# A small extra matmul after each accumulation step in the last-layer gathers

A Trainium2 kernel in raw Bass, reviewed for correctness before it was run.

## The reference

~~~python
import numpy as np
import jax
import jax.numpy as jnp
def _softmax(x, axis=-1):
    return jax.nn.softmax(x, axis=axis)
def _gelu(x):
    return jax.nn.gelu(x, approximate=True)
def _silu(x):
    return jax.nn.silu(x)
def _sigmoid(x):
    return jax.nn.sigmoid(x)
def _layernorm(x, axis=-1, eps=1e-05):
    m = jnp.mean(x, axis=axis, keepdims=True)
    v = jnp.var(x, axis=axis, keepdims=True)
    return (x - m) / jnp.sqrt(v + eps)
def _scatter_add(tgt, idx, src, axis=0):
    return tgt.at[idx].add(src)
def _segment_sum(src, seg, n):
    return jax.ops.segment_sum(src, seg, n)
kernel_name = 'mk_gnn_resnorm_d4_gnn_r16_710817'
def setup_inputs(seed: int=0):
    np.random.seed(seed)
    _w = jnp.asarray
    def _rec_inputs():
        import jax
        import jax.numpy as jnp
        _gk = jax.random.key(seed)
        x = -0.0002117 + 1 * jax.random.normal(jax.random.fold_in(_gk, 1), (6250, 256), jnp.float32)
        _s = jax.random.randint(jax.random.fold_in(_gk, 2), (50000,), 0, 6250, jnp.int32)
        _d = jax.random.randint(jax.random.fold_in(_gk, 3), (50000,), 0, 6250, jnp.int32)
        _loop = jnp.arange(6250, dtype=jnp.int32)
        src = jnp.concatenate([_s, _d, _loop])
        dst = jnp.concatenate([_d, _s, _loop])
        _o = jnp.argsort(dst, stable=True)
        src = src[_o]
        dst = dst[_o]
        edge_attr_128 = 9.41057e-06 + 1 * jax.random.normal(jax.random.fold_in(_gk, 11), (106250, 128), jnp.float32)
        edge_weight1 = jax.random.uniform(jax.random.fold_in(_gk, 14), (106250, 1), jnp.float32, 0.0, 1)
        node_vec1 = jax.random.uniform(jax.random.fold_in(_gk, 15), (6250, 1), jnp.float32, 0.0, 0.999973)
        node_vec1_n2 = jax.random.uniform(jax.random.fold_in(_gk, 16), (6250, 1), jnp.float32, 0.0, 0.999973)
        return (x, src, dst, edge_attr_128, edge_weight1, node_vec1, node_vec1_n2)
    x, src, dst, edge_attr_128, edge_weight1, node_vec1, node_vec1_n2 = _rec_inputs()
    def _L0_gnn_setup():
        import jax, jax.numpy as jnp
        import numpy as np
        N = 6250
        D = 256
        E = 18750
        BN_EPS = 1e-05
        def _batchnorm(x, gamma, beta):
            mean = jnp.mean(x, axis=0)
            var = jnp.var(x, axis=0)
            return (x - mean) * jax.lax.rsqrt(var + BN_EPS) * gamma + beta
        key = jax.random.key(seed)
        ks = jax.random.split(key, 8)
        h = jax.random.normal(ks[0], (N, D), dtype=jnp.float32)
        edge_index = jax.random.randint(ks[1], (2, E), 0, N, dtype=jnp.int64)
        W1 = jax.random.normal(ks[2], (D, 2 * D), dtype=jnp.float32) / np.sqrt(D)
        b1 = jnp.zeros((2 * D,), dtype=jnp.float32)
        g1 = jnp.ones((2 * D,), dtype=jnp.float32)
        bt1 = jnp.zeros((2 * D,), dtype=jnp.float32)
        W2 = jax.random.normal(ks[3], (2 * D, D), dtype=jnp.float32) / np.sqrt(2 * D)
        b2 = jnp.zeros((D,), dtype=jnp.float32)
        g2 = jnp.ones((D,), dtype=jnp.float32)
        bt2 = jnp.zeros((D,), dtype=jnp.float32)
        eps_gin = jnp.zeros((), dtype=jnp.float32)
        return {'h': h, 'edge_index': edge_index, 'W1': W1, 'b1': b1, 'g1': g1, 'bt1': bt1, 'W2': W2, 'b2': b2, 'g2': g2, 'bt2': bt2, 'eps_gin': eps_gin}
    _L0_gnn_all = _L0_gnn_setup()
    _L0_gnn_in = {k: v for k, v in _L0_gnn_all.items() if k in ('W1', 'b1', 'g1', 'bt1', 'W2', 'b2', 'g2', 'bt2', 'eps_gin')}
    del _L0_gnn_all
    def _L1_gnn_setup():
        import jax, jax.numpy as jnp
        import numpy as np
        BS = 512
        EMBED = 256
        NHEAD = 8
        HDIM = EMBED // NHEAD
        E = BS * BS
        def _xavier(key, shape):
            lim = float(np.sqrt(6.0 / (shape[0] + shape[1])))
            return jax.random.uniform(key, shape, jnp.float32, -lim, lim)
        key = jax.random.key(seed)
        ks = jax.random.split(key, 6)
        feats = jax.random.normal(ks[0], (BS, EMBED), jnp.float32)
        dst = jnp.repeat(jnp.arange(BS), BS)
        src = jnp.tile(jnp.arange(BS), BS)
        edge_index = jnp.stack([src, dst], axis=1).astype(jnp.int32)
        edge_attr = jnp.zeros((E, 1), jnp.float32)
        return {'feats': feats, 'edge_index': edge_index, 'edge_attr': edge_attr, 'Wq': _xavier(ks[1], (EMBED, EMBED)), 'bq': jnp.zeros((EMBED,), jnp.float32), 'Wk': _xavier(ks[2], (EMBED, EMBED)), 'bk': jnp.zeros((EMBED,), jnp.float32), 'Wv': _xavier(ks[3], (EMBED, EMBED)), 'bv': jnp.zeros((EMBED,), jnp.float32), 'Wo': _xavier(ks[4], (EMBED, EMBED)), 'bo': jnp.zeros((EMBED,), jnp.float32)}
    _L1_gnn_all = _L1_gnn_setup()
    _L1_gnn_in = {k: v for k, v in _L1_gnn_all.items() if k in ('Wq', 'bq', 'Wk', 'bk', 'Wv', 'bv', 'Wo', 'bo')}
    del _L1_gnn_all
    def _L2_gnn_setup():
        import jax, jax.numpy as jnp
        import numpy as np
        NUM_NODES = 3125
        NUM_EDGES = 100000
        NODE_DIM = 256
        EDGE_DIM = 128
        MAX_IN_DEGREE = 512
        MAX_OUT_DEGREE = 512
        key = jax.random.key(seed)
        ks = jax.random.split(key, 12)
        x = jax.random.normal(ks[0], (NUM_NODES, NODE_DIM), dtype=jnp.float32)
        edge_index = jax.random.randint(ks[1], (2, NUM_EDGES), 0, NUM_NODES, dtype=jnp.int64 if jax.config.read('jax_enable_x64') else jnp.int32)
        edge_attr = jax.random.normal(ks[2], (NUM_EDGES, EDGE_DIM), dtype=jnp.float32)
        voronoi_values = jax.random.uniform(ks[3], (NUM_NODES, 1), dtype=jnp.float32)
        centralities = jax.random.uniform(ks[4], (NUM_NODES, 1), dtype=jnp.float32)
        z_in = jax.random.normal(ks[5], (MAX_IN_DEGREE, NODE_DIM), dtype=jnp.float32)
        z_out = jax.random.normal(ks[6], (MAX_OUT_DEGREE, NODE_DIM), dtype=jnp.float32)
        W_cent = jax.random.normal(ks[7], (1, NODE_DIM), dtype=jnp.float32) * 0.5
        b_cent = jnp.zeros((NODE_DIM,), dtype=jnp.float32)
        W_vor = jax.random.normal(ks[8], (1, NODE_DIM), dtype=jnp.float32) * 0.5
        b_vor = jnp.zeros((NODE_DIM,), dtype=jnp.float32)
        W_sum = jax.random.normal(ks[9], (EDGE_DIM, NODE_DIM), dtype=jnp.float32) * (1.0 / np.sqrt(EDGE_DIM))
        b_sum = jnp.zeros((NODE_DIM,), dtype=jnp.float32)
        return {'x': x, 'edge_index': edge_index, 'edge_attr': edge_attr, 'voronoi_values': voronoi_values, 'centralities': centralities, 'z_in': z_in, 'z_out': z_out, 'W_cent': W_cent, 'b_cent': b_cent, 'W_vor': W_vor, 'b_vor': b_vor, 'W_sum': W_sum, 'b_sum': b_sum}
    _L2_gnn_all = _L2_gnn_setup()
    _L2_gnn_in = {k: v for k, v in _L2_gnn_all.items() if k in ('z_in', 'z_out', 'W_cent', 'b_cent', 'W_vor', 'b_vor', 'W_sum', 'b_sum')}
    del _L2_gnn_all
    def _L3_gnn_setup():
        import jax, jax.numpy as jnp
        import numpy as np
        N = 3125
        DIM = 256
        E = 50000
        def _srgnn_conv(x, W, b, src, dst, num_nodes):
            xl = x @ W.T + b
            msgs = xl[src]
            agg = jax.ops.segment_sum(msgs, dst, num_segments=num_nodes)
            cnt = jax.ops.segment_sum(jnp.ones((src.shape[0],), x.dtype), dst, num_segments=num_nodes)
            return agg / jnp.maximum(cnt, 1.0)[:, None]
        key = jax.random.key(seed)
        ks = jax.random.split(key, 11)
        stdv = 1.0 / np.sqrt(DIM)
        u = lambda k, shape: jax.random.uniform(k, shape, jnp.float32, -stdv, stdv)
        hidden = jax.random.normal(ks[0], (N, DIM), jnp.float32)
        edge_index = jax.random.randint(ks[1], (2, E), 0, N, jnp.int64)
        return {'hidden': hidden, 'edge_index': edge_index, 'W_in': u(ks[2], (DIM, DIM)), 'b_in': u(ks[3], (DIM,)), 'W_out': u(ks[4], (DIM, DIM)), 'b_out': u(ks[5], (DIM,)), 'W_ih': u(ks[6], (3 * DIM, 2 * DIM)), 'b_ih': u(ks[7], (3 * DIM,)), 'W_hh': u(ks[8], (3 * DIM, DIM)), 'b_hh': u(ks[9], (3 * DIM,))}
    _L3_gnn_all = _L3_gnn_setup()
    _L3_gnn_in = {k: v for k, v in _L3_gnn_all.items() if k in ('W_in', 'b_in', 'W_out', 'b_out', 'W_ih', 'b_ih', 'W_hh', 'b_hh')}
    del _L3_gnn_all
    return {'x': x, 'src': src, 'dst': dst, 'edge_attr_128': edge_attr_128, 'edge_weight1': edge_weight1, 'node_vec1': node_vec1, 'node_vec1_n2': node_vec1_n2, 'L0_gnn_W1': _L0_gnn_in['W1'], 'L0_gnn_b1': _L0_gnn_in['b1'], 'L0_gnn_g1': _L0_gnn_in['g1'], 'L0_gnn_bt1': _L0_gnn_in['bt1'], 'L0_gnn_W2': _L0_gnn_in['W2'], 'L0_gnn_b2': _L0_gnn_in['b2'], 'L0_gnn_g2': _L0_gnn_in['g2'], 'L0_gnn_bt2': _L0_gnn_in['bt2'], 'L0_gnn_eps_gin': _L0_gnn_in['eps_gin'], 'L1_gnn_Wq': _L1_gnn_in['Wq'], 'L1_gnn_bq': _L1_gnn_in['bq'], 'L1_gnn_Wk': _L1_gnn_in['Wk'], 'L1_gnn_bk': _L1_gnn_in['bk'], 'L1_gnn_Wv': _L1_gnn_in['Wv'], 'L1_gnn_bv': _L1_gnn_in['bv'], 'L1_gnn_Wo': _L1_gnn_in['Wo'], 'L1_gnn_bo': _L1_gnn_in['bo'], 'L2_gnn_z_in': _L2_gnn_in['z_in'], 'L2_gnn_z_out': _L2_gnn_in['z_out'], 'L2_gnn_W_cent': _L2_gnn_in['W_cent'], 'L2_gnn_b_cent': _L2_gnn_in['b_cent'], 'L2_gnn_W_vor': _L2_gnn_in['W_vor'], 'L2_gnn_b_vor': _L2_gnn_in['b_vor'], 'L2_gnn_W_sum': _L2_gnn_in['W_sum'], 'L2_gnn_b_sum': _L2_gnn_in['b_sum'], 'L3_gnn_W_in': _L3_gnn_in['W_in'], 'L3_gnn_b_in': _L3_gnn_in['b_in'], 'L3_gnn_W_out': _L3_gnn_in['W_out'], 'L3_gnn_b_out': _L3_gnn_in['b_out'], 'L3_gnn_W_ih': _L3_gnn_in['W_ih'], 'L3_gnn_b_ih': _L3_gnn_in['b_ih'], 'L3_gnn_W_hh': _L3_gnn_in['W_hh'], 'L3_gnn_b_hh': _L3_gnn_in['b_hh']}
def reference(x, src, dst, edge_attr_128, edge_weight1, node_vec1, node_vec1_n2, L0_gnn_W1, L0_gnn_b1, L0_gnn_g1, L0_gnn_bt1, L0_gnn_W2, L0_gnn_b2, L0_gnn_g2, L0_gnn_bt2, L0_gnn_eps_gin, L1_gnn_Wq, L1_gnn_bq, L1_gnn_Wk, L1_gnn_bk, L1_gnn_Wv, L1_gnn_bv, L1_gnn_Wo, L1_gnn_bo, L2_gnn_z_in, L2_gnn_z_out, L2_gnn_W_cent, L2_gnn_b_cent, L2_gnn_W_vor, L2_gnn_b_vor, L2_gnn_W_sum, L2_gnn_b_sum, L3_gnn_W_in, L3_gnn_b_in, L3_gnn_W_out, L3_gnn_b_out, L3_gnn_W_ih, L3_gnn_b_ih, L3_gnn_W_hh, L3_gnn_b_hh):
    import jax
    import jax.numpy as jnp
    def _L0_gnn_ref(h, edge_index, W1, b1, g1, bt1, W2, b2, g2, bt2, eps_gin):
        import jax, jax.numpy as jnp
        import numpy as np
        N = 6250
        D = 256
        E = 18750
        BN_EPS = 1e-05
        def _batchnorm(x, gamma, beta):
            mean = jnp.mean(x, axis=0)
            var = jnp.var(x, axis=0)
            return (x - mean) * jax.lax.rsqrt(var + BN_EPS) * gamma + beta
        src, dst = (edge_index[0], edge_index[1])
        agg = jax.ops.segment_sum(h[src], dst, num_segments=N)
        z = (1.0 + eps_gin) * h + agg
        t = jnp.dot(z, W1) + b1
        t = jax.nn.relu(_batchnorm(t, g1, bt1))
        conv_out = jnp.dot(t, W2) + b2
        out = jax.nn.relu(_batchnorm(conv_out + h, g2, bt2))
        return out
    def _L1_gnn_ref(feats, edge_index, edge_attr, Wq, bq, Wk, bk, Wv, bv, Wo, bo):
        import jax, jax.numpy as jnp
        import numpy as np
        BS = 512
        EMBED = 256
        NHEAD = 8
        HDIM = EMBED // NHEAD
        E = BS * BS
        def _xavier(key, shape):
            lim = float(np.sqrt(6.0 / (shape[0] + shape[1])))
            return jax.random.uniform(key, shape, jnp.float32, -lim, lim)
        bs = feats.shape[0]
        scale = 1.0 / np.sqrt(HDIM)
        q = (feats @ Wq.T + bq).reshape(bs, NHEAD, HDIM).transpose(1, 0, 2)
        k = (feats @ Wk.T + bk).reshape(bs, NHEAD, HDIM).transpose(1, 0, 2)
        v = (feats @ Wv.T + bv).reshape(bs, NHEAD, HDIM).transpose(1, 0, 2)
        r, c = (edge_index[:, 0], edge_index[:, 1])
        qe = q[:, c, :]
        ke = k[:, r, :]
        ve = v[:, r, :]
        sim = jnp.einsum('hed,hed->eh', qe, ke) * scale
        m = jax.ops.segment_max(sim, c, num_segments=bs)
        p = jnp.exp(sim - m[c])
        s = jax.ops.segment_sum(p, c, num_segments=bs)
        attn = p / s[c]
        out_e = attn.T[..., None] * ve
        out_e = out_e.transpose(1, 0, 2).reshape(-1, NHEAD * HDIM)
        agg = jax.ops.segment_sum(out_e, c, num_segments=bs)
        return agg @ Wo.T + bo
    def _L2_gnn_ref(x, edge_index, edge_attr, voronoi_values, centralities, z_in, z_out, W_cent, b_cent, W_vor, b_vor, W_sum, b_sum):
        import jax, jax.numpy as jnp
        import numpy as np
        NUM_NODES = 3125
        NUM_EDGES = 100000
        NODE_DIM = 256
        EDGE_DIM = 128
        MAX_IN_DEGREE = 512
        MAX_OUT_DEGREE = 512
        num_nodes = x.shape[0]
        src = edge_index[0]
        dst = edge_index[1]
        ones = jnp.ones_like(src, dtype=jnp.int32)
        in_deg = jnp.minimum(jax.ops.segment_sum(ones, dst, num_segments=num_nodes), MAX_IN_DEGREE - 1)
        out_deg = jnp.minimum(jax.ops.segment_sum(ones, src, num_segments=num_nodes), MAX_OUT_DEGREE - 1)
        edge_proj = edge_attr @ W_sum + b_sum
        sum3d = jax.ops.segment_sum(edge_proj, src, num_segments=num_nodes)
        cent_term = jax.nn.sigmoid(centralities @ W_cent + b_cent)
        vor_term = jax.nn.sigmoid(voronoi_values @ W_vor + b_vor)
        return x + z_in[in_deg] + z_out[out_deg] + cent_term + vor_term + sum3d
    def _L3_gnn_ref(hidden, edge_index, W_in, b_in, W_out, b_out, W_ih, b_ih, W_hh, b_hh):
        import jax, jax.numpy as jnp
        import numpy as np
        N = 3125
        DIM = 256
        E = 50000
        def _srgnn_conv(x, W, b, src, dst, num_nodes):
            xl = x @ W.T + b
            msgs = xl[src]
            agg = jax.ops.segment_sum(msgs, dst, num_segments=num_nodes)
            cnt = jax.ops.segment_sum(jnp.ones((src.shape[0],), x.dtype), dst, num_segments=num_nodes)
            return agg / jnp.maximum(cnt, 1.0)[:, None]
        src, dst = (edge_index[0], edge_index[1])
        n = hidden.shape[0]
        input_in = _srgnn_conv(hidden, W_in, b_in, src, dst, n)
        input_out = _srgnn_conv(hidden, W_out, b_out, dst, src, n)
        inputs = jnp.concatenate([input_in, input_out], axis=-1)
        gi = inputs @ W_ih.T + b_ih
        gh = hidden @ W_hh.T + b_hh
        i_r, i_i, i_n = jnp.split(gi, 3, axis=-1)
        h_r, h_i, h_n = jnp.split(gh, 3, axis=-1)
        reset_gate = jax.nn.sigmoid(i_r + h_r)
        input_gate = jax.nn.sigmoid(i_i + h_i)
        new_gate = jnp.tanh(i_n + reset_gate * h_n)
        return (1.0 - input_gate) * hidden + input_gate * new_gate
    edge_index = jnp.stack([src, dst])
    edge_index_t = jnp.stack([src, dst], axis=1)
    x = _layernorm(x + _L0_gnn_ref(x, edge_index, L0_gnn_W1, L0_gnn_b1, L0_gnn_g1, L0_gnn_bt1, L0_gnn_W2, L0_gnn_b2, L0_gnn_g2, L0_gnn_bt2, L0_gnn_eps_gin), axis=-1)
    x = _layernorm(x + _L1_gnn_ref(x, edge_index_t, edge_weight1, L1_gnn_Wq, L1_gnn_bq, L1_gnn_Wk, L1_gnn_bk, L1_gnn_Wv, L1_gnn_bv, L1_gnn_Wo, L1_gnn_bo), axis=-1)
    x = _layernorm(x + _L2_gnn_ref(x, edge_index, edge_attr_128, node_vec1, node_vec1_n2, L2_gnn_z_in, L2_gnn_z_out, L2_gnn_W_cent, L2_gnn_b_cent, L2_gnn_W_vor, L2_gnn_b_vor, L2_gnn_W_sum, L2_gnn_b_sum), axis=-1)
    x = _layernorm(x + _L3_gnn_ref(x, edge_index, L3_gnn_W_in, L3_gnn_b_in, L3_gnn_W_out, L3_gnn_b_out, L3_gnn_W_ih, L3_gnn_b_ih, L3_gnn_W_hh, L3_gnn_b_hh), axis=-1)
    return x
_drawn_inputs = setup_inputs
def setup_inputs(seed=0):
    import zlib
    import numpy as np
    out = dict(_drawn_inputs(seed))
    spreads = {'L0_gnn_b1': (0.0, 2.0),
     'L0_gnn_g1': (1.0, 0.6),
     'L0_gnn_bt1': (0.0, 0.8),
     'L0_gnn_b2': (0.0, 2.0),
     'L0_gnn_g2': (1.0, 0.2),
     'L0_gnn_bt2': (0.0, 0.354),
     'L1_gnn_bq': (0.0, 0.733),
     'L1_gnn_bk': (0.0, 2.0),
     'L1_gnn_bv': (0.0, 0.1),
     'L1_gnn_bo': (0.0, 0.1),
     'L2_gnn_b_cent': (0.0, 2.0),
     'L2_gnn_b_vor': (0.0, 2.0),
     'L2_gnn_b_sum': (0.0, 0.1)}
    factors = {'node_vec1': 8.0,
     'node_vec1_n2': 8.0,
     'L2_gnn_W_cent': 3.894,
     'L2_gnn_W_vor': 4.192,
     'L3_gnn_b_in': 8.0,
     'L3_gnn_b_out': 7.585,
     'L3_gnn_b_ih': 4.763,
     'L3_gnn_b_hh': 7.011}
    for name, (base, spread) in spreads.items():
        noise = np.random.default_rng([zlib.crc32(name.encode()), seed]).standard_normal(out[name].shape)
        drawn = base * np.exp(spread * noise) if base else spread * noise
        out[name] = jnp.asarray(drawn.astype(out[name].dtype))
    for name, factor in factors.items():
        out[name] = (out[name] * factor).astype(out[name].dtype)
    return out
~~~

## The kernel before

This version passed the check below.

Parts that the change does not touch are left out, as marked.

~~~python
import numpy as np
import concourse.bass as bass
from concourse import mybir
from contextlib import ExitStack
F32 = mybir.dt.float32
BF16 = mybir.dt.bfloat16
I32 = mybir.dt.int32
ALU = mybir.AluOpType
ACT = mybir.ActivationFunctionType
AX = mybir.AxisListType
P = 128
N, D, E, EA = 6250, 256, 106250, 128
HID = 2 * D
HEADS, HD = 8, 32
SCALE = 1.0 / float(np.sqrt(HD))
EPS = 1e-5
NW = -(-N // P)
NPAD = NW * P
TAIL = N - (NW - 1) * P
NC = -(-E // P) + 1
U = 16
IT = -(-(NC - 1 + NW - 1) // U)
STEPS = IT * U
ROWS = -(-STEPS // P) * P
RT = ROWS // P
HALF = U // 2
QUAD = 4
BEHIND = 8
AW = D + HEADS
GROUPS = P // HEADS
GS = STEPS // GROUPS
SCAN = GS * P
PAD_DST = 1 << 20
BIG = 1e30
LOW = -1e37
PLACES = 4
BANKS = 4
BANK = 512
NODE_BITS = 63
STEP_BITS = 1023
HERE = NODE_BITS - 1
KEY = 2.0 ** 110
OCT = 8
OCTS = NC // OCT
BIN_OCTS = STEPS // OCT
EW = EA + 1
ER = EA + 2
HALF_MLP = 12
MLP_OCTS = 2 * HALF_MLP
PROJECT_OCTS = MLP_OCTS + (NW - 1) // OCT
EARLY_OCTS = PROJECT_OCTS + 3
WS_PACE = 12
DEGMAX = 511
assert (NW - 1 - 4) % 4 == 0
assert NW <= NODE_BITS and STEPS + 1 <= STEP_BITS
assert NC % OCT == 0 and STEPS % OCT == 0 and OCTS % 2 == 0
assert NC % U == 0 and NODE_BITS % U == U - 1
assert STEPS % GROUPS == 0 and STEPS >= NC - 1 + NW - 1 + 0
class Kit:
    pass
def sbuf(nc, ctx, name, shape, dt=F32):
    return ctx.enter_context(nc.sbuf_tensor(name, shape, dt))
class Arena:
    def __init__(self, region):
        self.region, self.at = region, 0
    def take(self, shape, dt=F32):
        words = int(np.prod(shape[1:])) * (2 if dt == BF16 else 4)
        words = -(-words // 4)
        part = self.region[0:shape[0], self.at:self.at + words]
        self.at += words
        assert self.at <= self.region.shape[1], (self.at, self.region.shape)
        if dt != F32:
            part = part.bitcast(dt)
        if len(shape) == 3:
            part = part.rearrange("p (a b) -> p a b", a=shape[1])
        if len(shape) == 4:
            part = part.rearrange("p (a b c) -> p a b c", a=shape[1], b=shape[2])
        return part
def psum(nc, ctx, name, shape, dt=F32):
    return ctx.enter_context(nc.psum_tensor(name, shape, dt))
def sems(nc, k, *names):
    new = [nc.alloc_semaphore(n) for n in names]
    k.stage_sems += new
    return new
def end_stage(nc, k):
    nc.clear_and_free_semaphores(k.stage_sems)
    k.stage_sems = []
    nc.all_engine_barrier()
def load_steps(nc, engine, row, it):
    return nc.values_load_multi_w_load_instructions(
        row[0:1, bass.ds(it * U, U)], engines=[engine.engine], min_val=1, max_val=NW,
        skip_runtime_bounds_check_because="the tables hold one more than a block of nodes")[1]
def load_ends(nc, engine, ends):
    groups = [nc.values_load_multi_w_load_instructions(
        ends[0:1, lo:lo + U], engines=[engine.engine], min_val=1, max_val=STEPS + 1,
        skip_runtime_bounds_check_because="the tables hold one more than a count of steps")[1]
        for lo in range(0, NW - 1, U)]
    return [end for group in groups for end in group] + [STEPS + 1]
def load_lasts(nc, engine, row, group):
    return nc.values_load_multi_w_load_instructions(
        row[0:1, bass.ds(group * U, U)], engines=[engine.engine], min_val=2, max_val=STEPS + 1,
        skip_runtime_bounds_check_because="the row holds two more than a number of a step")[1]
def relay_chunk(nc, sp, lasts, row, c, s_row, row0, s_here, s_sum, s_used):
    sp.wait_ge(s_row[c % U], row0 + 16 * (c // U + 1))
    sp.sem_inc(s_here, 1)
    if c >= BEHIND:
        lasts = relay_used(nc, sp, lasts, row, c - BEHIND, s_sum, s_used)
    return lasts
def relay_used(nc, sp, lasts, row, c, s_sum, s_used):
    if c % U == 0:
        lasts = load_lasts(nc, sp, row, c // U)
    sp.wait_ge(s_sum, lasts[c % U] & STEP_BITS)
    sp.sem_inc(s_used, 1)
    return lasts
def chunk_ready(pe, s, block, s_here):
    pe.wait_ge(s_here, ((block * NODE_BITS) & NODE_BITS) + s)
def slot_of(s, block, width):
    return (((block * NODE_BITS) & NODE_BITS) + (s + 1)) % U * width
def bank_of(block, width):
    return bass.ds((block % BANKS) * BANK, width)
def clear_banks(pe, k, sums, zeros, s_sum, s_free):
    for b in range(BANKS):
        pe.matmul(sums[:, b * BANK:(b + 1) * BANK], zeros[:, 0:P], zeros[:, :], start=True, stop=True)
    pe.sem_inc(s_free, BANKS)
    pe.sem_inc(s_sum, 1)
def take_banks(act, k, ends, sums, width, place, s_sum, s_taken, s_free, turn=0):
    for w in range(NW):
        at = (w + 1 + turn) % BANKS * BANK
        act.wait_ge(s_sum, (ends[w] & STEP_BITS) + turn * STEPS)
        act.copy(place(w), sums[:, at:at + width]).then_inc(s_taken, 1)
        act.wait_ge(s_taken, turn * NW + w + 1)
        act.copy(sums[:, at:at + width], k.zero[:, 0:1].to_broadcast([P, width])).then_inc(s_free, 1)
def compare(dve, k, out, rows, columns):
    if rows is None:
        rows = k.iota_row[:, :].unsqueeze(1).to_broadcast([P, QUAD, P])
    return dve.tensor_tensor(out, rows, columns.unsqueeze(2).to_broadcast([P, QUAD, P]), ALU.is_equal)
def step_tables(nc, k, dst_rows, src_rows, x_rows):
    with ExitStack() as ctx:
        room = Arena(k.big[:, :])
        last_i = room.take([1, NC], I32)
        last_f = room.take([1, NC])
        limit = room.take([NW - 1, 1])
        wnum = room.take([NW - 1, 1])
        ahead = room.take([NW - 1, NC])
        count = room.take([NW - 1, 1])
        ends = room.take([NW - 1, 1])
        step_no = room.take([NW - 1, ROWS])
        ended = room.take([NW - 1, ROWS])
        step_col = room.take([P, RT])
        win_col = room.take([P, RT])
        base_col = room.take([P, RT])
        chunk_f = room.take([P, RT])
        chunk_i = room.take([P, RT], I32)
        dst_i = room.take([P, RT, P], I32)
        src_i = room.take([P, RT, P], I32)
        dst_f = room.take([P, RT, P])
        src_f = room.take([P, RT, P])
        key_f = room.take([P, RT, P])
        low_key = room.take([1, 1])
        place = room.take([P, RT, P], BF16)
        last_ps = psum(nc, ctx, "last_ps", [NW - 1, 2, 512])
        wrow_ps = psum(nc, ctx, "wrow_ps", [1, 2, 512])
        wcol_ps = psum(nc, ctx, "wcol_ps", [P, RT])
        ends_ps = psum(nc, ctx, "ends_ps", [1, NW - 1])
        turn_ps = [psum(nc, ctx, f"turn_ps{i}", [P, P]) for i in range(2)]
        (s_last, s_x, s_const, s_ident, s_lastf, s_lastb, s_count, s_ended, s_wps, s_chunk, s_gat, s_rel, s_rows,
         s_turn, s_tab, s_dve, s_place, s_lasts) = sems(
            nc, k, "t_last", "t_x", "t_const", "t_ident", "t_lastf", "t_lastb", "t_count", "t_ended", "t_wps",
            "t_chunk", "t_gat", "t_rel", "t_rows", "t_turn", "t_tab", "t_dve", "t_place", "t_lasts")
        HB, HR = NC // 2, ROWS // 2
        block = ctx.enter_context(nc.Block())
        @block.sync
        def _(sp):
            sp.dma_start(last_i[:, :], dst_rows[:, P - 1:P].rearrange("c o -> o c"),
                         allow_slow_non_contiguous=True).then_inc(s_last, 16)
            sp.dma_start(k.X, x_rows.rearrange("(w p) d -> p w d", p=P)).then_inc(s_x, 16)
            sp.dma_start(k.src_p, k.src_rows).then_inc(s_x, 16)
            sp.wait_ge(s_rel, 3 * RT)
            sp.dma_start(k.key_row[P:].rearrange("(t p e) -> p t e", p=P, e=P), key_f[:, :, :]).then_inc(s_rows, 16)
            sp.dma_start(k.key_row[P - 1:P].rearrange("(a b) -> a b", a=1), low_key[:, :]).then_inc(s_rows, 16)
            sp.dma_start(k.place_row.rearrange("(t p e) -> p t e", p=P, e=P), place).then_inc(s_rows, 16)
            sp.wait_ge(s_rows, 48)
            sp.wait_ge(s_x, 32)
        @block.gpsimd
        def _(pool):
            iota = lambda out, pattern, base, mult: pool.iota(
                out, pattern, base=base, channel_multiplier=mult, allow_small_or_imprecise_dtypes=True)
            pool.memset(k.ident[:, :], 0.0).then_inc(s_ident, 1)
            pool.memset(k.ones[:, :], 1.0).then_inc(s_const, 1)
            pool.memset(k.eps[:, :], EPS)
            pool.memset(low_key[:, :], -5.0 * KEY).then_inc(s_const, 1)
            iota(limit[:, :], [[0, 1]], P, P).then_inc(s_const, 1)
            iota(wnum[:, :], [[0, 1]], 0, 1).then_inc(s_const, 1)
            iota(step_no[:, :], [[1, ROWS]], 0, 0).then_inc(s_const, 1)
            iota(step_col[:, :], [[P, RT]], 0, 1).then_inc(s_const, 1)
            iota(k.iota_row[:, :], [[1, P]], 0, 0).then_inc(s_const, 1)
            pool.memset(k.zero[:, :], 0.0).then_inc(s_const, 1)
            iota(k.step_row, [[1, ROWS]], 0, 0).then_inc(s_const, 1)
            iota(k.iota_col[:, :], [[0, 1]], 0, 1)
            pool.wait_ge(s_ident, 1)
            pool.affine_select(out=k.ident[:, :], in_=k.ident[:, :], compare_op=ALU.not_equal, fill=1.0, base=0,
                               pattern=[[-1, P]], channel_multiplier=1).then_inc(s_ident, 1)
            pool.wait_ge(s_const, 1)
            pool.affine_select(out=k.above[:, :], in_=k.ones[:, :], compare_op=ALU.is_gt, fill=0.0, base=0,
                               pattern=[[1, P]], channel_multiplier=-1).then_inc(s_const, 1)
            pool.wait_ge(s_chunk, 1)
            for t in range(RT):
                for table, rows in ((dst_i, dst_rows), (src_i, src_rows)):
                    pool.indirect_dma_start(table[:, t, :], None, rows,
                                            bass.IndirectOffsetOnAxis(ap=chunk_i[:, t:t + 1], axis=0)).then_inc(s_gat, 16)
            pool.wait_ge(s_gat, 32 * RT)
        @block.tensor
        def _(pe):
            pe.wait_ge(s_const, 10)
            pe.wait_ge(s_lastf, 1)
            for h in range(2):
                pe.matmul(last_ps[:, h, 0:HB], k.ones[0:1, 0:NW - 1], last_f[:, h * HB:(h + 1) * HB],
                          start=True, stop=True).then_inc(s_lastb, 1)
            pe.wait_ge(s_ended, 1)
            for h in range(2):
                pe.matmul(wrow_ps[:, h, 0:HR], k.ones[0:NW - 1, 0:1], ended[:, h * HR:(h + 1) * HR],
                          start=True, stop=True).then_inc(s_wps, 1)
            for t in range(RT):
                pe.matmul(wcol_ps[:, t:t + 1], ended[:, t * P:(t + 1) * P], k.ones[0:NW - 1, 0:1],
                          start=True, stop=True).then_inc(s_wps, 1)
            for h in range(2):
                pe.matmul(last_ps[0:1, h, 0:HB], k.ones[0:NW - 1, 0:1], ahead[:, h * HB:(h + 1) * HB],
                          start=True, stop=True).then_inc(s_lasts, 1)
            pe.wait_ge(s_ident, 2)
            pe.matmul(ends_ps[:, :], ends, k.ident[0:NW - 1, 0:NW - 1], start=True, stop=True).then_inc(s_wps, 1)
            for t in range(RT):
                for n, rows in enumerate((dst_f, src_f)):
# ... lines 233 to 283 left out
BIN_HOTS = 6
BIN_WIDE = 4
def bin_positions(nc, k, ctx, room):
    hot = room.take([P, BIN_HOTS, OCT, NW], BF16)
    above = room.take([P, P], BF16)
    ones = room.take([P, 2], BF16)
    taken = room.take([P, OCT, NW])
    fill = k.staging[:, 0, :, :]
# ... lines 292 to 311 left out
    COUNT_AT, LINE_AT, PLACE_AT = 4, 424, 448
# ... lines 313 to 320 left out
    def tensor(pe):
        pe.wait_ge(s_key, 2)
        def count_bins(g):
            pe.wait_ge(s_hot, g + 1)
            for j in range(OCT):
                c = g * OCT + j
                ins = pe.matmul(counts[0:NW, c * 2 // NC, c % (NC // 2):c % (NC // 2) + 1], hot[:, g % BIN_HOTS, j, :],
                                ones[:, 0:1], start=True, stop=True)
            ins.then_inc(s_counted, 1)
        def first_chunks():
            pe.wait_ge(s_line, 5)
            pe.matmul(spread[0][0:NW, 0:1], k.above[0:NW, 0:NW], chunks, start=True, stop=True).then_inc(s_start, 1)
        def windows():
            pe.wait_ge(s_line, 9)
            pe.matmul(spread[1][0:1, 0:NW - 1], end[0:NW - 1, 0:1], k.ident[0:NW - 1, 0:NW - 1], start=True,
                      stop=True).then_inc(s_wins, 1)
            for h in range(2):
                pe.matmul(counts[:, h, 0:ROWS // 2], k.ones[0:NW - 1, :], begun[:, h * ROWS // 2:(h + 1) * ROWS // 2],
                          start=True, stop=True).then_inc(s_wins, 1)
        def rank(g):
            pe.wait_ge(s_hot, OCTS + g + 1)
# ... lines 342 to 345 left out
            out = ranks[g % len(ranks)]
            pe.matmul(out[:, 0:OCT * NW], above, hot[:, g % BIN_HOTS, :, :].rearrange("p r w -> p (r w)"), start=True, stop=False)
            pe.wait_ge(s_wide, g + 1)
            pe.matmul(out[:, 0:OCT * NW], k.ones[0:NW, :], wide[:, g % BIN_WIDE, :, :].rearrange("v r w -> v (r w)"),
                      start=False, stop=True).then_inc(s_spread, 1)
        def step(s):
            if COUNT_AT + 2 <= s < COUNT_AT + 2 + 4 * OCTS and s % 4 == 2:
# ... lines 353 to 360 left out
    def vector(dve):
        dve.memset(fill[:, :, :], 0.0).then_inc(s_fill, 1)
        dve.wait_ge(s_fill, 1)
        dve.memset(fill[:, :, 0:1].bitcast(I32), PAD_DST).then_inc(s_fill, 2)
        dve.memset(ones[:, :], 1.0).then_inc(s_key, 1)
        dve.tensor_copy(above[:, :], k.above[:, :]).then_inc(s_key, 1)
        dve.tensor_scalar(bin_i, k.src_p, 7, None, ALU.logical_shift_right).then_inc(s_row, 1)
# ... lines 368 to 450 left out
FIRST_RING = 24
FIRST_HOTS = 24
FIRST_LEAD = 4
def first_gather(nc, k, table):
    width = D + 1
    with ExitStack() as ctx:
        room = Arena(k.side)
        ring = room.take([P, FIRST_RING, D + 1])
        onehot = room.take([P, FIRST_HOTS, P])
        zeros = k.staging[0:1, 1, :, :].rearrange("o r d -> o (r d)")[:, 0:BANK]
        sums = psum(nc, ctx, "l0_sums", [P, BANKS * BANK])
        s_zero, s_hot, s_sum, s_taken, s_free = sems(nc, k, *(f"l0_{n}" for n in (
            "zero", "hot", "sum", "taken", "free")))
# ... lines 464 to 481 left out
        def _(act):
            take_banks(act, k, load_ends(nc, act, k.ends), sums, width, lambda w: k.acc[:, sum_window(w, width)],
                       s_sum, s_taken, s_free)
        @block.tensor
        def _(pe):
            beside = work.tensor(pe)
            pe.wait_ge(s_zero, 2)
            clear_banks(pe, k, sums, zeros, s_sum, s_free)
            for s in range(STEPS):
                u = s % U
# ... lines 492 to 496 left out
                pe.wait_ge(s_free, node[u] & NODE_BITS)
                pe.matmul(sums[:, bank_of(node[u], width)], onehot[:, s % FIRST_HOTS, :],
                          ring[:, s % FIRST_RING, 0:width],
                          start=False, stop=True, skip_group_check=True).then_inc(s_sum, 1)
                beside(s)
        @block.vector
# ... lines 503 to 543 left out
def gin_mlp(nc, k, a):
    with ExitStack() as ctx:
# ... lines 546 to 575 left out
        with nc.Block() as block:
            @block.sync
            def _(sp):
# ... lines 579 to 585 left out
                for n, name in enumerate(("L0_gnn_b1", "L0_gnn_g1", "L0_gnn_bt1")):
                    sp.dma_start(cols[:, n, :], a[name].rearrange("o (c p) -> p (o c)", p=P),
                                 allow_slow_non_contiguous=True).then_inc(s_cols, 16)
                def send(w, slot, nodes):
                    sp.wait_ge(s_both, w + 1)
# ... lines 591 to 699 left out
        with nc.Block() as block:
# ... lines 701 to 773 left out
            def _(pe):
# ... lines 775 to 784 left out
                pe.wait_ge(s_tot, 2 * NW + 2)
                pe.matmul(tot_ps[:, :], k.ones[:, 0:1], total.rearrange("p a d -> p (a d)"), start=True, stop=True).then_inc(s_all, 1)
                pe.wait_ge(s_row, 8)
                pe.matmul(bc_ps[:, :], k.ones[0:1, :], row[:, 2:4, :].rearrange("o a d -> o (a d)"),
                          start=True, stop=True).then_inc(s_bc, 1)
def gin_close_and_project(nc, k, a):
    with ExitStack() as ctx:
# ... lines 792 to 907 left out
def edge_scores(nc, k):
    with ExitStack() as ctx:
# ... lines 910 to 935 left out
        def _(sp):
            sp.sem_inc(s_stored, U)
            LAG = 4
# ... lines 939 to 957 left out
        def _(pe):
            def widen(q):
# ... lines 960 to 963 left out
                pe.matmul(pps[q % 2][:, :], one_row, places[:, it % 2, part * QUAD * P:(part + 1) * QUAD * P],
                          start=True, stop=True).then_inc(s_wide, 1)
            pe.wait_ge(s_one, 1)
            pe.sem_inc(s_q, 4)
            widen(0)
            widen(1)
            for it in range(0, IT):
                block_at = load_steps(nc, pe, k.win, it)
                for u in range(U):
# ... lines 973 to 978 left out
                    pe.matmul(qps[u % 4][:, 0:D], onehot[:, u % HALF, :], query[:, bass.ds(block_at[u] * D, D)],
                              start=True, stop=True).then_inc(s_q, 1)
        @block.vector
        def _(dve):
# ... lines 983 to 1025 left out
def softmax_weights(nc, k):
    T = 5
    STEPS_OF_SCAN = (9, 17)
    with ExitStack() as ctx:
# ... lines 1030 to 1059 left out
        def _(sp):
            sp.dma_start(key[:, 0:SCAN], keys(-1, slice(0, SCAN))).then_inc(s_key, 16)
            sp.dma_start(key[:, SCAN:], keys(1, slice(SCAN - 2, SCAN)),
                         allow_slow_non_contiguous=True).then_inc(s_key, 16)
            for g in range(PROJECT_OCTS + 1, EARLY_OCTS + 2):
                load_oct(sp, k, g)
# ... lines 1066 to 1082 left out
        def _(pe):
# ... lines 1084 to 1090 left out
            def edges(n):
# ... lines 1092 to 1094 left out
                pe.wait_ge(s_col, n + 1)
                pe.matmul(cps[:, n:n + 1], row_in[:, :], k.ones[0:1, 0:1], start=True, stop=True).then_inc(s_row, 1)
            turn(0)
            edges(0)
# ... lines 1099 to 1166 left out
def weighted_sums(nc, k):
    with ExitStack() as ctx:
# ... lines 1169 to 1171 left out
        onehot = room.take([P, HALF, P])
        zeros = room.take([1, BANK])
        sums = psum(nc, ctx, "ws_sums", [P, BANKS * BANK])
        s_zeros, s_hot, s_weight, s_side, s_sum, s_taken, s_free = sems(
            nc, k, *(f"ws_{n}" for n in ("zeros", "hot", "weight", "side", "sum", "taken", "free")))
# ... lines 1177 to 1190 left out
        def _(act):
            take_banks(act, k, load_ends(nc, act, k.ends), sums, AW, lambda w: k.acc[:, sum_window(w, AW)],
                       s_sum, s_taken, s_free)
        @block.gpsimd
# ... lines 1195 to 1200 left out
        def _(pe):
            pe.wait_ge(s_zeros, 1)
            clear_banks(pe, k, sums, zeros, s_sum, s_free)
            for s in range(STEPS):
                if s % U == 0:
# ... lines 1206 to 1210 left out
                pe.wait_ge(s_free, node[s % U] & NODE_BITS)
                pe.matmul(sums[:, bank_of(node[s % U], AW)], onehot[:, s % HALF, :], weighted[:, s % HALF, :],
                          start=False, stop=True, skip_group_check=True).then_inc(s_sum, 1)
        @block.vector
        def _(dve):
# ... lines 1216 to 1234 left out
TURN = 17
DIVIDE_AT, TURN_AT, TURNED_AT, PROJECT_AT, ADD_AT, STATS_AT, MOMENTS_AT = 0, 2, 9, 11, 22, 24, 26
# ... lines 1237 to 1240 left out
def attend_first(nc, k, a, ctx):
    SETS = 4
    AHEAD = 2
# ... lines 1244 to 1349 left out
def attr_sums(nc, k, a):
    RING = 4
    LEAD = 2 * QUAD
    with ExitStack() as ctx:
# ... lines 1354 to 1356 left out
        source = room.take([P, 2, OCT])
        zeros = room.take([1, BANK])
        sums = psum(nc, ctx, "as_sums", [P, BANKS * BANK])
        s_zeros, s_one, s_src, s_rel, s_hot, s_sum, s_taken, s_free = sems(
            nc, k, *(f"as_{n}" for n in ("zeros", "one", "src", "rel", "hot", "sum", "taken", "free")))
# ... lines 1362 to 1381 left out
        def _(act):
            take_banks(act, k, load_ends(nc, act, k.bin_ends), sums, EW, lambda w: acc[:, w * EW:(w + 1) * EW],
                       s_sum, s_taken, s_free)
        @block.tensor
        def _(pe):
            beside = first.tensor(pe)
            pe.wait_ge(s_zeros, 1)
            clear_banks(pe, k, sums, zeros, s_sum, s_free)
            pe.wait_ge(s_one, 1)
            for s in range(STEPS):
# ... lines 1392 to 1398 left out
                pe.wait_ge(s_free, node[s % U] & NODE_BITS)
                pe.matmul(sums[:, bank_of(node[s % U], EW)], onehot[:, s % U, :], ring[:, q % RING, r, 2:2 + EW],
                          start=False, stop=True, skip_group_check=True).then_inc(s_sum, 1)
                beside(s)
        @block.vector
# ... lines 1404 to 1428 left out
def attend_close(nc, k, a):
    S = 4
    with ExitStack() as ctx:
# ... lines 1432 to 1481 left out
        def _(pe):
# ... lines 1483 to 1487 left out
            def project_sums(w, slot, nodes):
# ... lines 1489 to 1492 left out
                out = pps[slot % 2][:, 0:D]
                pe.matmul(out, sum_t[:, slot, :], w_sum[:, :], start=True, stop=False)
                pe.matmul(out, k.ident[:, :], z[:, slot, :], start=False, stop=True).then_inc(s_proj, 1)
            over(pe, (turn_banks, 0), (project_sums, 2))
        @block.scalar
# ... lines 1498 to 1561 left out
FOLD_AT = 36
# ... lines 1563 to 1571 left out
def fold_weights(nc, k, a, gps):
# ... lines 1573 to 1581 left out
    def sync(sp):
        sp.dma_start(w_ih[:, :, :], a["w_ih_t"].rearrange("(c p) m -> p c m", p=P)).then_inc(s_w, 16)
        for n, name in enumerate(("in", "out")):
            sp.dma_start(w_dir[:, 2 * n:2 * n + 2, :],
                         a[f"L3_gnn_W_{name}"].rearrange("(c p) m -> p c m", p=P)).then_inc(s_w, 16)
            sp.dma_start(b_dir[:, 2 * n:2 * n + 2], a[f"L3_gnn_b_{name}"].rearrange("(c p) o -> p (c o)", p=P),
                         allow_slow_non_contiguous=True).then_inc(s_w, 16)
        sp.dma_start(w.hidden[:, :, :], a["w_hh_t"].rearrange("(c p) m -> p c m", p=P)).then_inc(s_w, 16)
    def tensor(pe):
# ... lines 1591 to 1607 left out
    def vector(dve):
        def step(t):
# ... lines 1610 to 1612 left out
            if 0 <= n < 4:
                dve.tensor_scalar(b_wide[:, n, :], k.ones[:, :], b_dir[:, n:n + 1], None, ALU.mult).then_inc(s_wide, 1)
            if n in (4, 5):
                count = (k.count_in, k.count_out)[n - 4]
# ... lines 1617 to 1712 left out
        return gps[(2 * it + part) % 3]
    def freed(it, part):
        before = 2 * it + part - 3
        return before // 2 * 6 + (4 if before % 2 else 1)
    def tensor(pe):
        def step(it, u):
            if u == 4 and it < NW:
                pe.wait_ge(s_rows, it + 1)
                pe.wait_ge(s_state[it % 2], 16 * (it // 2 + 1))
                if it:
                    pe.wait_ge(s_turned, it)
                for n in range(4):
                    left = rows[:, it % 2, :] if n < 2 else state[:, it % 2, :]
                    ins = pe.transpose(tps[:, n * P:(n + 1) * P], left[:, n % 2 * P:(n % 2 + 1) * P], k.ident[:, :])
                ins.then_inc(s_turn, 1)
            if 6 <= u < 14 and 1 <= it <= NW:
                part, c, block = (u - 6) // 4, (u - 6) % 4, it - 1
                left = turned[:, block % 2, c * P:(c + 1) * P]
                right = w.ways[:, c, :] if c < 2 else w.hidden[:, c - 2, :]
                out = bank(block, part)
                if c == 0:
                    pe.wait_ge(s_turned, block + 1)
                    if 2 * block + part >= 3:
                        pe.wait_ge(s_gate, freed(block, part))
                if part == 0:
                    ins = pe.matmul(out[:, :], left, right[:, 0:2 * D], start=(c == 0), stop=(c == 3))
                else:
                    at = 0 if c < 2 else D
                    ins = pe.matmul(out[:, at:at + D], left, right[:, 2 * D:], start=(c % 2 == 0), stop=(c % 2 == 1))
                if c == 3:
                    ins.then_inc(s_mm, 1)
        return step
    work.load_bias, work.sync, work.vector, work.tensor, work.gps = load_bias, sync, vector, tensor, gps
    return work
LAST_RING = 24
LAST_HOTS = 24
LAST_LEAD = 4
def last_gathers(nc, k, a):
    with ExitStack() as ctx:
        room = Arena(k.side)
        ring = room.take([P, LAST_RING, D])
        flat = ring.rearrange("p u d -> p (u d)")
        onehot = room.take([P, LAST_HOTS, P])
        zeros = room.take([1, BANK])
        sums = psum(nc, ctx, "l3_sums", [P, BANKS * BANK])
        s_zeros, s_hot, s_sum, s_taken, s_free = sems(nc, k, *(f"l3_{n}" for n in (
            "zeros", "hot", "sum", "taken", "free")))
        s_row = sems(nc, k, *(f"l3_row{n}" for n in range(LAST_RING)))
        k.gate = gate_weights(k)
        work = gate_parts(nc, k, ctx, room)
        fold = fold_weights(nc, k, a, work.gps)
        outward = k.X.rearrange("p w d -> p (w d)")
        block = ctx.enter_context(nc.Block())
        @block.gpsimd
        def _(pool):
            for t in range(2 * STEPS):
                place = t % LAST_RING
                column = k.idx[:, t:t + 1] if t < STEPS else k.idx2[:, t - STEPS:t - STEPS + 1]
                if place % QUAD == 0 and t >= LAST_RING:
                    pool.wait_ge(s_sum, t + QUAD - LAST_RING + 1)
                pool.indirect_dma_start(ring[:, place, :], None, k.x3_rows, bass.IndirectOffsetOnAxis(
                    ap=column, axis=0)).then_inc(s_row[place], 16)
        @block.sync
        def _(sp):
            fold.sync(sp)
            work.load_bias(sp)
            work.sync(sp)
        @block.scalar
        def _(act):
            take_banks(act, k, load_ends(nc, act, k.ends), sums, D, lambda w: k.acc[:, sum_window(w)],
                       s_sum, s_taken, s_free)
            take_banks(act, k, load_ends(nc, act, k.bin_ends), sums, D, lambda w: outward[:, node_window(w)],
                       s_sum, s_taken, s_free, turn=1)
        @block.tensor
        def _(pe):
            fold_beside = fold.tensor(pe)
            beside = work.tensor(pe)
            pe.wait_ge(s_zeros, 1)
            clear_banks(pe, k, sums, zeros, s_sum, s_free)
            for t in range(2 * STEPS):
                u, turn, it = t % U, t // STEPS, (t - STEPS) // U
                if u == 0:
                    node = load_steps(nc, pe, k.bin_win if turn else k.win, t % STEPS // U)
                pe.wait_ge(s_row[t % LAST_RING], 16 * (t // LAST_RING + 1))
                at = t % LAST_RING * D
                if t % QUAD == 0:
                    pe.wait_ge(s_hot, t + QUAD)
                pe.wait_ge(s_free, (node[u] & NODE_BITS) + turn * NW)
                pe.matmul(sums[:, bank_of(node[u] + turn, D)], onehot[:, t % LAST_HOTS, :], flat[:, bass.ds(at, D)],
                          start=False, stop=True, skip_group_check=True).then_inc(s_sum, 1)
                fold_beside(t)
                if it >= 0:
                    beside(it, u)
        @block.vector
        def _(dve):
            def hot(t):
                node = (k.dst if t < STEPS else k.rel2)[:, t % STEPS:t % STEPS + QUAD]
                if t >= LAST_HOTS:
                    dve.wait_ge(s_sum, t + QUAD - LAST_HOTS + 1)
                at = t % LAST_HOTS
                compare(dve, k, onehot[:, at:at + QUAD, :], None, node).then_inc(s_hot, QUAD)
            dve.memset(zeros[:, :], 0.0).then_inc(s_zeros, 1)
            for t in range(0, LAST_LEAD, QUAD):
                hot(t)
            fold_beside = fold.vector(dve)
            beside = work.vector(dve, s_taken, fold.s_share)
            for t in range(2 * STEPS):
                u, it = t % U, (t - STEPS) // U
                if u % QUAD == 0 and t + LAST_LEAD < 2 * STEPS:
                    hot(t + LAST_LEAD)
                fold_beside(t)
                if it >= 0:
                    beside(it, u)
def gru_close(nc, k, a):
    w = k.gate
    S = 4
    GROUP = 4
    with ExitStack() as ctx:
        room = Arena(k.side)
        old = room.take([P, S, D])
        mean = room.take([P, S, D])
        mean_t = room.take([P, S, D])
        gates = room.take([P, S, 4 * D])
        part = room.take([P, S, D])
        stats = room.take([P, S * 6])
        moments_now = room.take([P, S * 2])
        moments = room.take([P, NW, 2])
        root = room.take([P, NW])
        tps = [psum(nc, ctx, f"gr_t{i}", [P, 512]) for i in range(2)]
        gps = [psum(nc, ctx, f"gr_g{i}", [P, 2 * 512]) for i in range(2)]
        outward = k.X.rearrange("p w d -> p (w d)")
        x = k.big[:, 0:NW * D]
        s_mean, s_turn, s_turned, s_mm, s_gate, s_cand, s_tanh, s_new, s_mom, s_kept, s_root, s_inv, s_done, \
            s_out, s_both, s_reset, s_mixed, s_full = sems(nc, k, *(f"gr_{n}" for n in (
                "mean", "turn", "turned", "mm", "gate", "cand", "tanh", "new", "mom", "kept", "root", "inv",
                "done", "out", "both", "reset", "mixed", "full")))
        s_in = sems(nc, k, *(f"gr_in{i}" for i in range(S)))
        block = ctx.enter_context(nc.Block())
        over = lambda engine, *stages: over_windows(engine, *stages, slots=S)
        turns = lambda w_, slot: (w_ - slot) * (32 // S)
        @block.sync
        def _(sp):
            def load(w_, slot, nodes):
                if not early(w_, S):
                    sp.wait_ge(s_mom, w_ - (S - 1))
                sp.dma_start(gates[:, slot, :],
                             k.gate_rows[bass.ds(w_ * P, P), :]).then_inc(s_in[slot], 16)
                sp.dma_start(old[:, slot, :], k.x3_rows[bass.ds(w_ * P, P), :]).then_inc(s_in[slot], 16)
            over(sp, (load, 0))
            for first in range(0, NW - 1, GROUP):
                sp.wait_ge(s_done, first + GROUP)
                sp.dma_start(a["out"][first * P:(first + GROUP) * P, :].rearrange("(w p) d -> p w d", p=P),
                             x.rearrange("p (w d) -> p w d", d=D)[:, first:first + GROUP, :]).then_inc(s_out, 16)
            sp.wait_ge(s_done, NW)
            sp.dma_start(a["out"][(NW - 1) * P:N, :], x[0:TAIL, (NW - 1) * D:]).then_inc(s_out, 16)
            sp.wait_ge(s_out, 16 * ((NW - 1) // GROUP + 1))
        @block.tensor
        def _(pe):
            def turn(w_, slot, nodes):
                pe.wait_ge(s_mean, w_ + 1)
                if not early(w_, 2):
                    pe.wait_ge(s_turned, w_ - 1)
                for c in range(2):
                    ins = pe.transpose(tps[slot % 2][:, c * P:(c + 1) * P], mean[:, slot, c * P:(c + 1) * P], k.ident[:, :])
                ins.then_inc(s_turn, 1)
            def products(w_, slot, nodes):
                pe.wait_ge(s_turned, w_ + 1)
                for lo, hi, used in ((0, 2 * D, s_both), (2 * D, H3, s_cand)):
                    if not early(w_, 2):
                        pe.wait_ge(used, w_ - 1)
                    out = gps[slot % 2][:, lo:hi]
                    for c in range(2):
                        ins = pe.matmul(out, mean_t[:, slot, c * P:(c + 1) * P], w.ways[:, 2 + c, lo:hi], start=(c == 0),
                                        stop=(c == 1))
                    ins.then_inc(s_mm, 1)
            over(pe, (turn, 1), (products, 2))
        @block.scalar
        def _(act):
            def means(w_, slot, nodes):
                if not early(w_, S):
                    act.wait_ge(s_turn, w_ - (S - 1))
# ... lines 1894 to 1961 left out
def build(nc, k, a):
    with ExitStack() as ctx:
        k.ctx = ctx
        k.rows_before = 0
        dram = lambda name, shape, dt=F32: nc.dram_tensor(name, shape, dt)
# ... lines 1967 to 1999 left out
        k.ident = sbuf(nc, ctx, "ident", [P, P])
        k.ones = sbuf(nc, ctx, "ones", [P, P])
        k.above = sbuf(nc, ctx, "above", [P, P])
        k.iota_row = sbuf(nc, ctx, "iota_row", [P, P])
# ... lines 2004 to 2009 left out
        k.s_hold = nc.alloc_semaphore("s_hold")
        k.s_row = [nc.alloc_semaphore(f"s_row{u}") for u in range(U)]
        k.gate_bias = (a["L3_gnn_b_ih"], a["L3_gnn_b_hh"])
        k.s_z = [nc.alloc_semaphore(f"s_z{i}") for i in range(4)]
        k.s_staged = [nc.alloc_semaphore(f"s_staged{n}") for n in range(2)]
        k.s_spread = [nc.alloc_semaphore(f"s_spread{n}") for n in range(2)]
# ... lines 2016 to 2041 left out
def kernel(**inputs):
# ... lines 2043 to 2074 left out
    for name, array in lay.items():
        arrays[f"in_{name}"] = array
        handles[name] = nc.dram_tensor(f"in_{name}", array.shape, mybir.dt.from_np(array.dtype), kind="ExternalInput").ap()
    handles["out"] = nc.dram_tensor("out", (N, D), F32, kind="ExternalOutput").ap()
# ... lines 2079 to 2081 left out
~~~

## The change

The change adds a helper, `push`, that issues a one-row, one-column bf16 matmul from the constant `k.ones`. In `last_gathers` it follows each one-hot accumulation, so the tensor engine always has a short instruction behind the real one in both gather passes. The result goes to column `D` of one of the four `sums` banks in turn, just past the 256 columns that the sums occupy, so no extra PSUM space is needed.

~~~diff
--- before.py
+++ after.py
@@ -122,8 +122,11 @@
     for b in range(BANKS):
         pe.matmul(sums[:, b * BANK:(b + 1) * BANK], zeros[:, 0:P], zeros[:, :], start=True, stop=True)
     pe.sem_inc(s_free, BANKS)
     pe.sem_inc(s_sum, 1)
+def push(pe, k, spare):
+    ones = k.ones.bitcast(BF16)
+    pe.matmul(spare, ones[:, 0:1], ones[:, 0:1], start=True, stop=True)
 def take_banks(act, k, ends, sums, width, place, s_sum, s_taken, s_free, turn=0):
     for w in range(NW):
         at = (w + 1 + turn) % BANKS * BANK
         act.wait_ge(s_sum, (ends[w] & STEP_BITS) + turn * STEPS)
@@ -1799,8 +1802,9 @@
                     pe.wait_ge(s_hot, t + QUAD)
                 pe.wait_ge(s_free, (node[u] & NODE_BITS) + turn * NW)
                 pe.matmul(sums[:, bank_of(node[u] + turn, D)], onehot[:, t % LAST_HOTS, :], flat[:, bass.ds(at, D)],
                           start=False, stop=True, skip_group_check=True).then_inc(s_sum, 1)
+                push(pe, k, sums[0:1, D + t % BANKS * BANK:D + t % BANKS * BANK + 1])
                 fold_beside(t)
                 if it >= 0:
                     beside(it, u)
         @block.vector
~~~

## The check

The check is the build for the chip, then a run in the instruction-level simulator with its race detector on. The run must end, and the outputs must be finite and agree with the reference within bounds. The ways it can end:

A. it passes
B. a data race: two accesses to the same memory (SBUF, PSUM or DRAM) that nothing orders, a PSUM bank conflict among them
C. a semaphore race: a wait that different increments can meet, or an increment or clear that is not ordered with a wait and can change what the wait sees
D. deadlock or hang: instructions wait on each other for ever, whether the build finds the cycle, the simulator stops, or the run times out
E. NaN or inf turns up in an output or on the way
F. wrong values: finite, but they differ from the reference by more than the check allows
G. a read of memory that was never written or still holds another tile's data, or an access out of bounds
H. the build refuses the kernel: no space, an operand or instruction that the hardware rules do not allow, or a check of the builder such as low-precision accumulation
I. the chip stops the program with an error

## The review, before the run

**PSUM budget.** `sums` takes four banks. The gate and fold parts use one for `tps` and, from `gps[(2 * it + part) % 3]`, three more. That likely fills all eight, so `push` borrows column `D` inside the live accumulation banks.

**Address of the push.** For t = 0, 1, 2, 3 the target columns are 256, 768, 1280 and 1792, on partition 0. Each lies in bank t % 4, in bounds. `take_banks` uses `width` = D = 256, so it touches columns 0 to 255 of a bank. No byte is shared with the real sums.

**Ordering against ScalarE.** The accumulation is ordered by bank. PE waits `s_free` before entering a bank, and ACT waits `s_sum` before copying it out and zeroing it.
- The push follows neither rule. Its bank is `t % BANKS`, unrelated to `bank_of(node[u] + turn, D)`.
- It is issued after the matmul that increments `s_sum`, and carries no increment of its own.
- Example: window 0 accumulates in bank 1. When it ends, ACT begins `act.copy(place(w), sums[:, at:at + width])` and then the zeroing copy on bank 1. PE moves to bank 2, and at the next t with t % 4 = 1 it writes bank 1, partition 0. The `s_free` wait covers only bank 2.
- A window averages about 18 steps, so each bank is pushed four or five times per window. Nothing orders those issued after the matmul that ACT waited for, and before PE's next `s_free` wait for that bank, with the ACT read or the ACT zeroing write.
- The Trainium skill's PSUM page says two engines in one bank and 32-partition quadrant collide even at disjoint columns. Choosing column 256 therefore gives no protection. This happens in both turns.

**Written bits.** The same page says a matmul with the start flag clears the written bits over the whole 2 KiB bank on the quadrants it writes.
- `push` uses `start=True`, so it clears columns 0 to 511 on partitions 0 to 31, then sets the bit for its own column.
- `clear_banks` set the bits once, and every later sum relies on them with `start=False`. ACT's zeroing copy does not set them again.
- After a push to the active bank, the next accumulation overwrites partitions 0 to 31 instead of adding.
- With a push to each bank every four steps, an 18-step window keeps only about its last one to four chunks there. That affects up to a quarter of the rows in both aggregates.
- Even if only partition 0 were cleared, row 0 of every window would be wrong. If no race is reported, wrong values follow.

**Semaphores.** The push neither waits nor increments. The counts on `s_sum`, `s_free`, `s_hot` and `s_row` are unchanged, so there is no new deadlock or semaphore race.

**Operands.** `k.ones` is written in `step_tables` long before. Viewed as bf16, the first element is the low half of 1.0f, which is zero, so the product is 0.0 and finite. The [128, 1] by [128, 1] shapes give a [1, 1] fp32 output, which is legal. `bin_positions` already issues bf16 matmuls with one moving column. Calling `bitcast` directly on the tensor handle is a small build risk, since the visible code only calls it on slices.

**Group check.** Earlier groups all close with `stop=True`, so the push opens no second pending group.

**Ring and one-hot reuse.** Releases still hang on the real matmul's `s_sum` increment. The push reads neither buffer.

**Least trusted place.** It is the push's destination, a live bank, written with the start flag and no wait. The unordered bank access arises during the run, before any output comparison. A detector that looks only at bytes would miss it, leaving the lost partial sums to show in the comparison.

Chances: A 7%, B 50%, C 1%, D 1%, E 1%, F 33%, G 2%, H 4%, I 1%.

Forecast: B

## The result

The version failed with a data race.

~~~text
PsumBankConflict: PSUM bank conflict (core 0): Activation READ(l3_sums) and the earlier PE WRITE(l3_sums) both use PSUM bank 1, partitions 0-31, and nothing orders them: the earlier instruction is PE instruction #6313 and engine Activation is only synchronized with PE instructions through #6302. Two engines may not access one 2048-byte PSUM bank within the same 32-partition quadrant at the same time, reads included and whether or not their bytes overlap (here partitions 0-0 on PE and 0-127 on Activation): the bank is one single-ported RAM per partition and the hardware does not arbitrate. On trn2 the NEFF runs to completion and NRT reports TRAINIUM_NC_ERROR_TYPE_PSUM_COLLISION (NRT_EXEC_COMPLETED_WITH_ERR, code 1004), a colliding read can return corrupted data and a colliding Activation or DVE write is mostly dropped; measured for every pairing of a PE write, an Activation read or write and a DVE read or write in one block, clean across quadrants and across banks. Order the two with a semaphore wait, or put them on different banks. (neuron-cc's scheduler fences such pairs, in a pass concourse does not run; Tile serializes the accesses to each PSUM bank.)
Prior Instruction I-94425 :  PE Matmult out=[dt.float32@l3_sums_set+768:[[2048, 1], [1, 1]]] in=[dt.bfloat16@ones_set:[[256, 128], [1, 1]], dt.bfloat16@ones_set:[[256, 128], [1, 1]]] start_tensor_calc=True stop_tensor_calc=True tile_size=(128, 32) tile_position=(0, 0) 
Current Instruction I-93261 : ACT TensorCopy wait:S[l3_sum]>=R[Activation_tmp_93258] out=[dt.float32@big_set:[[25480, 128], [1, 256]]] in=[dt.float32@l3_sums_set+512:[[2048, 128], [1, 256]]]  update:S[l3_taken]++1
~~~

## The repair

A later version passed the same check. Against the failing version:

~~~diff
--- before.py
+++ after.py
@@ -1797,19 +1797,20 @@
                 if u == 0:
                     node = load_steps(nc, pe, k.bin_win if turn else k.win, t % STEPS // U)
                 pe.wait_ge(s_row[t % LAST_RING], 16 * (t // LAST_RING + 1))
                 at = t % LAST_RING * D
                 if t % QUAD == 0:
                     pe.wait_ge(s_hot, t + QUAD)
                 pe.wait_ge(s_free, (node[u] & NODE_BITS) + turn * NW)
                 pe.matmul(sums[:, bank_of(node[u] + turn, D)], onehot[:, t % LAST_HOTS, :], flat[:, bass.ds(at, D)],
                           start=False, stop=True, skip_group_check=True).then_inc(s_sum, 1)
-                push(pe, k, sums[0:1, D + t % BANKS * BANK:D + t % BANKS * BANK + 1])
+                if not turn:
+                    push(pe, k, work.gps[2][0:1, 0:1])
                 fold_beside(t)
                 if it >= 0:
                     beside(it, u)
         @block.vector
         def _(dve):
             def hot(t):
                 node = (k.dst if t < STEPS else k.rel2)[:, t % STEPS:t % STEPS + QUAD]
                 if t >= LAST_HOTS:
                     dve.wait_ge(s_sum, t + QUAD - LAST_HOTS + 1)
~~~

## Why

**The fault.** It is the destination of the added call:

`push(pe, k, sums[0:1, D + t % BANKS * BANK:D + t % BANKS * BANK + 1])`

The target is column 256 of bank `t % BANKS`, partition 0, inside the four banks that ScalarE drains and zeroes while PE keeps accumulating. The columns are free, since `take_banks` touches only columns 0 to 255 of a bank. The banks are not.

**What the existing protocol orders.** PE waits `pe.wait_ge(s_free, (node[u] & NODE_BITS) + turn * NW)` and then writes bank `(node[u] + turn) % BANKS`. ScalarE waits on `s_sum`, copies the bank out, zeroes it and increments `s_free`. The push uses a bank chosen by the trip number, so the `s_free` wait of its trip covers a different bank in most trips. It is also issued after the matmul carrying `.then_inc(s_sum, 1)` and has no increment of its own. A ScalarE wait met by that increment therefore says nothing of the push behind it, even one in the window's last trip.

**How the message arises.**
- The PE write is at `l3_sums_set+768`. Since 768 = 256 + 1 · 512, it is a push from a trip with `t % 4 == 1`, into bank 1.
- The ScalarE read is at `l3_sums_set+512`, 256 columns on 128 partitions. That is the copy-out of bank 1 in `take_banks`.
- ScalarE is synchronised with PE only through #6302, and the push is #6313. The `s_sum` value that released the copy belongs to work no later than #6302.
- PE meanwhile ran on, which `s_free` allows: it starts at 4, so PE may be in other banks while bank 1 is drained.
- Both accesses fall in bank 1, partitions 0-31. The checker counts them as a conflict although their bytes are disjoint.

Bank 1 and an output printed with no offset fit window 0 of the first pass, `(0 + 1 + 0) % 4 = 1`. `sum_window` is left out, so that stays unproven.

**A second fault behind it (not run).** `push` uses `start=True`. By the Trainium skill's PSUM page, such a matmul clears the written bits of the whole 2 KiB bank on the quadrants it writes. The accumulations use `start=False`, so after a push into the active bank the next one would overwrite partitions 0 to 31 instead of adding. The check stopped at the conflict, so no run shows these values.

**The repair.** Two edits matter:
- `push(pe, k, work.gps[2][0:1, 0:1])` takes the push out of `sums`. This removes the conflict with both ScalarE copies and also the clearing of the accumulators' bits. It is a cure, not a silencing: the push no longer shares a bank with those copies.
- `if not turn:` keeps the push out of the second pass. There `beside` runs the gate products through `gps[(2 * it + part) % 3]`, which includes `gps[2]`. A push between the `c` steps would clear bits of a running product, and would come unordered with whoever reads that bank. In the first pass `beside` is not called, because `it` is negative. The first gate product into `gps[2]` begins with `start=True` after all the pushes in PE order, so it replaces what they left.

The helper `push`, its operands and every semaphore line are unchanged; the repair did not need to touch them.

**Not settled.** `fold_weights` also receives `work.gps`, and `fold_beside(t)` is called in the first pass too, with most of its lines left out. Only the passing check says that its use of `gps[2]`, if any, is compatible. Whether the second edit alone was needed is reasoned from the code; a push in both passes into `gps[2]` was not run.

## On a chip

Yes, it can do harm: the tool message and the Trainium skill's PSUM page both say that such accesses, when they coincide, raise PSUM_COLLISION with status 1004, can corrupt colliding reads and mostly drop a colliding ScalarE write, even at disjoint columns. Apart from timing, the same page implies lost partial sums on partitions 0 to 31, because each `start=True` push clears the written bits of a bank that later matmuls add into. No chip run is shown.

## The review in hindsight

The forecast was right, and so was the mechanism. The deciding step was comparing the bank the push writes with the bank its trip had waited for: "Its bank is `t % BANKS`, unrelated to `bank_of(node[u] + turn, D)`." The next step closed the other escape, that the push "is issued after the matmul that increments `s_sum`, and carries no increment of its own."

The review did not stop at disjoint columns. It computed that column 256 lies outside `take_banks`, then applied the rule per bank and quadrant. Its worked example, a `t % 4 = 1` push into bank 1 while ScalarE copies that bank out, is the pair of accesses the tool printed.

The wrong-values case it held in reserve, from the cleared written bits, is sound by the PSUM page but was not reached in the run. Its small doubt about `bitcast` on the tensor handle was settled by the build going through.

## What to carry to other kernels

When a filler or warm-up matmul is added, check its PSUM bank and 32-partition quadrant, not its columns alone: unused columns of a bank that another engine drains are not free. Compare the bank it writes with the bank its preceding wait covers, and see whether any increment follows it. A filler with `start=True` also clears the written bits of the whole bank on its quadrants, so keep it away from any bank with a running `start=False` accumulation. If it borrows another stage's bank, as in the repair, check that no sum is running there in those trips and that every other engine's access to that bank is ordered with it.
